# A change to a kernel

A Trainium2 kernel in Tile for eight cores. Each change is traced through the code before it is run; then its result is given, and at the end why.

## The inputs

From the reference program:

~~~python
kernel_name = 'mk_seq_preln_d1_jaxref_r4_b820ba'
~~~

The reference program's inputs, by name, type and shape, before any split over the cores:

~~~text
L0_attn_x: bfloat16 [4, 1024, 256]
L0_attn_wq: bfloat16 [256, 256]
L0_attn_bq: bfloat16 [256]
L0_attn_wk: bfloat16 [256, 256]
L0_attn_bk: bfloat16 [256]
L0_attn_wv: bfloat16 [256, 256]
L0_attn_bv: bfloat16 [256]
L0_attn_wo: bfloat16 [256, 256]
L0_attn_bo: bfloat16 [256]
L0_ffn_wqkv: bfloat16 [2, 256, 1536]
L0_ffn_q_scale: bfloat16 [2, 64]
L0_ffn_k_scale: bfloat16 [2, 64]
L0_ffn_wo: bfloat16 [2, 512, 256]
L0_ffn_ln_g: bfloat16 [2, 256]
L0_ffn_ln_b: bfloat16 [2, 256]
L0_ffn_w1: bfloat16 [2, 256, 1364]
L0_ffn_b1: bfloat16 [2, 1364]
L0_ffn_w2: bfloat16 [2, 682, 256]
L0_ffn_b2: bfloat16 [2, 256]
~~~

## The kernel

This version passes the check below. Parts that the changes do not touch are left out, as marked.

~~~python
import numpy as np
import ml_dtypes
import concourse.bass as bass
import concourse.tile as tile
from concourse import mybir
from concourse.libnrt import (
    PhysicalAddress,
    get_dma_mask_from_physical,
    logical_to_physical_core_id,
)
F32 = mybir.dt.float32
BF = mybir.dt.bfloat16
AF = mybir.ActivationFunctionType
OP = mybir.AluOpType
POOL = mybir.EngineType.Pool
GROUPS = [list(range(8))]
HID = 682
C0 = 32
NT = C0 + 640
LN2 = float(np.log(2.0))
def input_shard_spec():
    hb = "hbm"
    return {
        "L0_attn_x": (("core_a", "core_b"), None, None),
        "L0_attn_wq": (None, hb),
        "L0_attn_wk": (None, hb),
        "L0_attn_wv": (None, hb),
        "L0_attn_bq": (hb,),
        "L0_attn_bk": (hb,),
        "L0_attn_bv": (hb,),
    }
def _bf(a):
    return np.ascontiguousarray(a.astype(np.float32)).astype(ml_dtypes.bfloat16)
def _consts():
# ... lines 35 to 52 left out
    tab = np.tile(tab, (4, 1, 1))
# ... lines 54 to 58 left out
def _peer(arm, rank):
    base = arm.logical - arm.logical % 8
    phys = logical_to_physical_core_id(base + rank, arm.node_id_4, trn_type="TRN2")
    pa = PhysicalAddress.from_phys(phys)
    return pa, get_dma_mask_from_physical(arm.pa.phys, phys)
# ... lines 64 to 77 left out
def _program(tc, ins, outs, consts, pid, par, gp, safe):
    nc = tc.nc
    V, A, P, T, S = nc.vector, nc.scalar, nc.gpsimd, nc.tensor, nc.sync
# ... lines 81 to 84 left out
    cp = es.enter_context(tc.sbuf_pool(name="const", bufs=1))
# ... lines 86 to 91 left out
    def pS():
        return psS.tile([128, 2, 512], F32, name="pS")
    def pm(shape=None, dt=F32):
        return ps3.tile(shape or [128, 512], dt, name="pm", tag="m")
    pq = pm
    A.preload_act_table_set("natural_log_exp_and_others")
    inv = None if safe else gp.tile([128, 128], F32, name="inv")
    xt = cp.tile([128, 8, 256], BF, name="xt")
    xv = x[0].rearrange("(w p) d -> p w d", p=128)
    fix = cp.tile([128, 772], BF, name="fix")
    ident, ones, blk, onec = fix[:, 0:128], fix[:, 128:256], fix[:, 256:260], fix[:, 260:388]
    maskt = fix[:, 388:644]
    causal = fix[:, 644:772]
    wa = cp.tile([128, 3, 2, 128], BF, name="wa")
    for j in range(4):
        S.dma_start(out=xt[:, 2 * j : 2 * j + 2, :], in_=xv[:, 2 * j : 2 * j + 2, :])
    A.dma_start(out=fix[:], in_=d_fix[:, :])
    for i, n in enumerate(("wq", "wk", "wv")):
        A.dma_start(out=wa[:, i], in_=ins["L0_attn_" + n][:, :].rearrange("(c p) d -> p c d", p=128))
    vrow = cp.tile([1, 5120], BF, name="vrow", tag="vg")
# ... lines 112 to 120 left out
    bvb = cp.tile([128, 128], BF, name="bvb")
    P.dma_start(out=bvb[:], in_=ins["L0_attn_bv"][:].unsqueeze(0).to_broadcast([128, 128]))
    hsel = cp.tile([128, 8], F32, name="hsel")
    P.dma_start(out=hsel[:], in_=d_hsel[:, :])
    hm = cp.tile([128, 1], F32, name="hm")
    S.dma_start(out=hm[:], in_=d_hm[bass.ds(pid, 1), :, :].rearrange("o p f -> (o p) f"))
    xo = cp.tile([128, 5, 256], BF, name="xo")
    S.dma_start(out=xo[:, 0, :], in_=x[0, bass.ds(par * 384, 128), :])
# ... lines 129 to 131 left out
    xrow = cp.tile([1, 256], BF, name="xrow")
    S.dma_start(out=xrow[:], in_=x[0, bass.ds(par * 383, 1), :])
    woa = cp.tile([128, 2, 256], BF, name="woa")
    S.dma_start(out=woa[:], in_=ins["L0_attn_wo"][:, :].rearrange("(c p) d -> p c d", p=128))
    wv = cp.tile([128, 2, 2, 512], BF, name="wv")
    wtmp = [cp.tile([128, 2, 1024], BF, name=f"wtmp{l}", tag="wtmp") for l in range(2)]
    wo = cp.tile([128, 2, 4, 256], BF, name="wo")
    w1 = cp.tile([128, 2, 2, 1364], BF, name="w1")
    w2 = cp.tile([128, 2, 6, 256], BF, name="w2")
    tab = cp.tile([128, 4, 640], BF, name="tab")
    S.dma_start(out=tab[:], in_=d_tab[:, :, :])
# ... lines 143 to 146 left out
        S.dma_start(out=wv[:, l], in_=wsrc[:, :, 1024:1536])
        S.dma_start(out=w1[:, l], in_=ins["L0_ffn_w1"][l].rearrange("(c p) d -> p c d", p=128))
        S.dma_start(out=wo[:, l], in_=ins["L0_ffn_wo"][l].rearrange("(c p) d -> p c d", p=128))
# ... lines 150 to 152 left out
        S.dma_start(out=w2[0:42, l, 5], in_=ins["L0_ffn_w2"][l, 640:682, :])
    def col(dst, off, width=128, start=True, stop=True):
        T.matmul(dst, lhsT=vrow[0:1, off : off + width], rhs=onec[0:1, 0:1], start=start, stop=stop)
    ca = cp.tile([128, 2], F32, name="ca")
# ... lines 157 to 159 left out
    V.tensor_scalar(out=ca[:, 0:1], in0=pc[:, 0:1], scalar1=0.25, scalar2=None, op0=OP.mult)
    V.tensor_copy(out=ca[:, 1:2], in_=pc[:, 1:2])
    eps = cp.tile([128, 1], F32, name="eps")
    V.memset(eps[:], 1e-5)
    rb = cp.tile([128, 1], F32, name="rb")
    V.memset(rb[:], 8.0 * LN2)
    mhalf = cp.tile([128, 1], F32, name="mhalf")
    V.memset(mhalf[:], -0.5)
    onew = cp.tile([1, 129], BF, name="onew")
    V.memset(onew[:], 1.0)
    va = cp.tile([128, 8, 8, 17], BF, name="va")
    P.memset(va[:], 1.0)
    zt = cp.tile([128, 2, 1024], BF, name="zt")
    kT = cp.tile([128, 1024], BF, name="kT")
    qv = cp.tile([128, 8, 1024], BF, name="qv", tag="qv")
    def prologue(b):
        for j in (2 * b, 2 * b + 1):
            mv = wk2.tile([128, 2, 2], F32, name="mv")
            for i in range(2):
                st = wk2.tile([128, 6], F32, name="st")
                V.bn_stats(out=st[:], in_=xt[:, 2 * j + i, :])
                V.bn_aggr(out=mv[:, i, :], in_=st[:])
            rs = wk2.tile([128, 2], F32, name="rs")
# ... lines 183 to 185 left out
            for i in range(2):
                z = wk2.tile([128, 256], BF, name="z")
# ... lines 188 to 200 left out
        qt = wk2.tile([128, 512], BF, name="qt")
# ... lines 202 to 207 left out
        for v in range(8):
            V.tensor_scalar(
                out=qv[:, v, b * 512 + near : b * 512 + near + 256], in0=qt[:, near : near + 256],
                scalar1=hsel[:, v : v + 1], scalar2=None, op0=OP.mult,
            )
        for v in range(8):
            P.tensor_scalar(
                out=qv[:, v, b * 512 + far : b * 512 + far + 256], in0=qt[:, far : far + 256],
                scalar1=hsel[:, v : v + 1], scalar2=1.0, op0=OP.mult, op1=OP.mult,
            )
# ... lines 218 to 224 left out
        V.tensor_tensor(
            out=va[:, b * 4 : b * 4 + 4, :, 0:16],
            in0=pv[:].rearrange("p w (h d) -> p w h d", d=16),
            in1=bvb[:].rearrange("p (h d) -> p h d", d=16).unsqueeze(1).to_broadcast([128, 4, 8, 16]),
            op=OP.add,
        )
    ot_own = cp.tile([128, 1024], BF, name="ot_own")
    acc = {}
    def stir(ap, n, rhs=None):
        for _ in range(n):
            T.matmul(ap, lhsT=ident, rhs=fix[:, 0 : ap.shape[-1]] if rhs is None else rhs, start=True, stop=True, skip_group_check=True)
    def warm(n):
        t = pS()
        for i in range(n):
            stir(t[:, i % 2, :], 1)
    def max_a(qi):
        mx = wk2.tile([128, 8], F32, name="mx")
        n = 128 * qi + 128
        for h in range(8):
            s = pS()
            q = qv[:, h, qi * 128 : qi * 128 + 128]
            flat = s[:].rearrange("p j m -> p (j m)")
            for k0 in range(0, n, 512):
                k1 = min(n, k0 + 512)
                T.matmul(flat[:, k0:k1], lhsT=q, rhs=kT[:, k0:k1], start=True, stop=True)
            T.matmul(flat[:, n - 128 : n], lhsT=maskt[:, 128:256], rhs=ident, start=False, stop=True, skip_group_check=True)
            V.tensor_reduce(out=mx[:, h : h + 1], in_=flat[:, 0:n], axis=mybir.AxisListType.X, op=OP.max)
            V.tensor_scalar(
                out=hn[0][:, h // 4, 128 * (h % 4) : 128 * (h % 4) + 128], in0=ident,
                scalar1=mx[:, h : h + 1], scalar2=-1.0, op0=OP.mult, op1=OP.mult,
            )
    def scores_a(qi, kb):
        if safe and kb == qi:
            max_a(qi)
        s = pS()
        for j in range(2):
            T.matmul(
                s[:, j, :].rearrange("p (v q) -> p v q", v=4), lhsT=kT[:, kb * 128 : kb * 128 + 128],
                rhs=qv[:, 4 * j : 4 * j + 4, qi * 128 : qi * 128 + 128], start=True, stop=not safe,
            )
            if safe:
                if qi == kb:
                    T.matmul(
                        s[:, j, :].rearrange("p (v q) -> p v q", v=4), lhsT=ident,
                        rhs=maskt[:, 128:256].unsqueeze(1).to_broadcast([128, 4, 128]), start=False, stop=False,
                    )
                T.matmul(s[:, j, :], lhsT=onec, rhs=hn[0][:, j, 0:512], start=False, stop=True)
        pe = wk4.tile([128, 8, 128], BF, name="pe", tag="pex")
        A.activation(out=pe[:], in_=s[:].rearrange("p j (v q) -> p (j v) q", v=4), func=AF.Exp)
        if qi == kb:
            V.tensor_tensor(out=pe[:], in0=pe[:], in1=causal.unsqueeze(1).to_broadcast([128, 8, 128]), op=OP.min)
        return pe
    def values_a(pe, qi, kb):
        if qi not in acc:
            acc[qi] = (psA.tile([128, 8, 17], F32, name="pa", tag="pa"), [0])
        po, count = acc[qi]
        for h in range(8):
            T.matmul(
                po[:, h, :], lhsT=pe[:, h, :], rhs=va[:, kb, h, :], start=count[0] == 0, stop=count[0] >= 8 * qi,
                skip_group_check=True,
            )
            count[0] += 1
        if count[0] == 8 * (qi + 1):
            finish_a(qi, po)
            del acc[qi]
    def finish_a(qi, po):
        rc = wk2.tile([128, 8], F32, name="rc")[:] if safe else inv[:, 8 * qi : 8 * qi + 8]
        V.reciprocal(out=rc, in_=po[:, :, 16])
        on = wk2.tile([128, 8, 16], BF, name="on")
        V.tensor_tensor(
            out=on[:], in0=po[:, :, 0:16], in1=rc.unsqueeze(2).to_broadcast([128, 8, 16]), op=OP.mult
        )
        op_ = pq([128, 128], BF)
        T.transpose(out=op_[:], in_=on[:].rearrange("p h d -> p (h d)"), identity=ident)
        V.tensor_copy(out=ot_own[:, qi * 128 : qi * 128 + 128], in_=op_[:])
    ot_own = cp.tile([128, 1024], BF, name="ot_own")
    pending = []
    blocks = [(qi, kb) for qi in (3, 2, 0, 4, 1, 5, 6, 7) for kb in [qi] + list(range(qi))]
    def attend_a(n, flush=False):
        for _ in range(n):
            qi, kb = blocks.pop(0)
            pending.append((scores_a(qi, kb), qi, kb))
            if len(pending) > 2:
                values_a(*pending.pop(0))
        while flush and pending:
            values_a(*pending.pop(0))
    ot = cp.tile([128, 2, NT], BF, name="ot")
    P.memset(ot[:, :, 0 : C0 + 128], 0.0)
    def exchange_a(w):
        here = slice(C0 + 128 * w, C0 + 128 * w + 128)
        shared = [ot[:, :, here]]
        if w == 1:
            shared.append(ot[:, :, 0 : C0 + 128])
        with tc.collective(replica_groups=GROUPS, shared_outs=shared, sems=1, alternate_barrier_sems=True) as cc:
            (sem,) = cc.sems
            for arm in tc.SwitchCoreId([POOL]):
                r = arm.logical % 8
                h = r % 2
                def parts(dst):
                    g = w - 1 + 4 * (dst % 2)
                    out_ = [(here, slice(128 * g, 128 * g + 128))]
                    if w == 1 and dst % 2:
                        out_.append((slice(0, C0 + 128), slice(384 - C0, 512)))
                    return out_
                n = 0
                for dst in (r ^ 1, r):
                    pa, mask = _peer(arm, dst)
                    for d, s_ in parts(dst):
                        cc.remote_dma(
                            ot[:, h, d], ot_own[:, s_], remote_sem=sem, pid=pa.pnc, routing_id=pa.rid,
                            dma_engine_mask=mask,
                        )
                    n += _peer_mask(arm, dst, r) * len(parts(r))
                cc.wait_inc(sem, n, acquire=shared)
    lc = []
    rot = cp.tile([128, 2, 2, 2, 2, 640], BF, name="rot", tag="big")
    qsx = cp.tile([1, 2, 2, 2, 4, 32], BF, name="qsx")
    wp = cp.tile([128, 2, 2, 4, 2, 4, 32], BF, name="wp")
    def layer_constants(l):
        if l == 0:
            for i, n in enumerate(("ffn_q_scale", "ffn_k_scale")):
                P.tensor_copy(
                    out=qsx[:, i].rearrange("p l a h d -> p (l a) h d"),
                    in_=vrow[0:1, voff[n] : voff[n] + 128].rearrange("p (g d) -> p g d", d=32)
                    .unsqueeze(2).to_broadcast([1, 4, 4, 32]),
                )
        for c in range(2):
            for ab in range(2):
                V.tensor_copy(
                    out=wp[:, l, c, :, ab],
                    in_=wtmp[l][:, c, :].rearrange("p (g h a d) -> p g h a d", g=4, h=4, a=2)[:, :, :, ab, :],
                )
        if l == 0:
            S.dma_start(
                out=wtmp[1][:], in_=ins["L0_ffn_wqkv"][1].rearrange("(c p) d -> p c d", p=128)[:, :, 0:1024]
            )
        pc = pm([128, 10])
        for i, n in enumerate(("ffn_q_scale", "ffn_k_scale")):
            for ab in range(2):
                T.matmul(
                    pc[:, 2 * i + ab : 2 * i + ab + 1],
                    lhsT=qsx[0:1, i, l, ab].rearrange("p h d -> p (h d)"),
                    rhs=onec[0:1, 0:1], start=True, stop=True,
                )
        for i, n in enumerate(("ffn_ln_g", "ffn_ln_b", "ffn_b2")):
            for c in range(2):
                col(pc[:, 4 + 2 * i + c : 5 + 2 * i + c], voff[n] + l * 256 + c * 128)
        cl = cp.tile([128, 10], F32, name=f"cl{l}")
        V.tensor_copy(out=cl[:], in_=pc[:])
        pb = pm([128, 12])
        for i in range(12):
            o = (i // 6) * HID + (i % 6) * 128
            w = 128 if i % 6 < 5 else 42
            col(pb[0:w, i : i + 1], voff["ffn_b1"] + l * 1364 + o, w)
        b1 = cp.tile([128, 12], F32, name=f"b1{l}")
        for g in range(2):
            V.tensor_copy(out=b1[:, 6 * g : 6 * g + 5], in_=pb[:, 6 * g : 6 * g + 5])
            V.tensor_copy(out=b1[0:42, 6 * g + 5 : 6 * g + 6], in_=pb[0:42, 6 * g + 5 : 6 * g + 6])
        tcs, tss = rot[:, l, 0], rot[:, l, 1]
        for k in range(2):
            for ab in range(2):
                V.tensor_scalar(
                    out=tcs[:, ab, k, :], in0=tab[:, 2 * k, :], scalar1=cl[:, 2 * k + ab : 2 * k + ab + 1], scalar2=None,
                    op0=OP.mult,
                )
                V.tensor_scalar(
                    out=tss[:, ab, k, :], in0=tab[:, 2 * k + 1, :], scalar1=cl[:, 2 * k + 1 - ab : 2 * k + 2 - ab],
                    scalar2=-1.0 if ab == 0 else 1.0, op0=OP.mult, op1=OP.mult,
                )
        lc.append((cl, b1, tcs, tss))
    x1 = cp.tile([128, 2, NT], BF, name="x1")
    u0 = cp.tile([128, 2, NT], BF, name="u0", tag="u")
    def lnorm(*args):
        for _ in lnorm_steps(*args):
            pass
    def lnorm_steps(src, dst, n, runs=1):
        cut = (lambda t: t.rearrange("p (r m) -> p r m", r=runs)) if runs > 1 else (lambda t: t)
        size = "S" if n < 130 else "L"
        room = 129 if n < 130 else 258
        pmn = pm([128, n])
        for c in range(2):
            T.matmul(cut(pmn[:]), lhsT=ones, rhs=src[c], start=c == 0, stop=c == 1)
        yield
        xc = wk2.tile([128, 2, room], BF, name="xc", tag="xc" + size)[:, :, 0:n]
        for c in range(2):
            V.tensor_tensor(out=cut(xc[:, c, :]), in0=src[c], in1=cut(pmn[:]), op=OP.subtract)
        sq = wk2.tile([128, 2, room], BF, name="lsq", tag="lsq" + size)[:, :, 0:n]
        V.tensor_tensor(out=sq, in0=xc, in1=xc, op=OP.mult)
        yield
        cols = [(o, 128) for o in range(n % 128, n, 128)]
        if n % 128:
            cols.append((0, n % 128))
        pvr = pm([128, len(cols)])
        for i, (o, _) in enumerate(cols):
            for c in range(2):
                T.matmul(pvr[:, i : i + 1], lhsT=sq[:, c, o : o + 128], rhs=ones[:, 0:1], start=c == 0, stop=c == 1)
        var = wk2.tile([128, 3], F32, name="var")[:, 0 : len(cols)]
        V.tensor_scalar(out=var, in0=pvr[:], scalar1=1e-5, scalar2=None, op0=OP.add)
        rstd = wk2.tile([128, 3], BF, name="rstd")[:, 0 : len(cols)]
        P.tensor_tensor(out=rstd, in0=var, in1=mhalf[:].to_broadcast([128, len(cols)]), op=OP.pow)
        yield
        prs = pm([128, n])
        for i, (o, m) in enumerate(cols):
            T.matmul(
                prs[:, o : o + m], lhsT=rstd[:, i : i + 1].to_broadcast([128, 128]), rhs=ident[:, 0:m], start=True, stop=True
            )
        yield
        V.tensor_tensor(out=dst, in0=xc, in1=prs[:].unsqueeze(1).to_broadcast([128, 2, n]), op=OP.mult)
    def join_a(w):
        for _ in join_steps(w):
            pass
    def join_steps(w):
        t0, n = (C0 - 1, 129) if w == 0 else (C0 + 128 * w, 128)
        py = pq([128, 2, n])
        bo = voff["attn_bo"]
        for c in range(2):
            for k in range(2):
                T.matmul(
                    py[:, c, :], lhsT=woa[:, k, c * 128 : c * 128 + 128], rhs=ot[:, k, t0 : t0 + n],
                    start=k == 0, stop=False,
                )
            T.matmul(
                py[:, c, :], lhsT=vrow[0:1, bo + c * 128 : bo + c * 128 + 128], rhs=onew[:, 0:n], start=False, stop=False
            )
            if w == 0:
                T.matmul(py[:, c, 0:1], lhsT=xrow[0:1, c * 128 : c * 128 + 128], rhs=onec[0:1, 0:1], start=False, stop=False)
                T.matmul(py[:, c, 1:129], lhsT=xo[:, 0, c * 128 : c * 128 + 128], rhs=ident, start=False, stop=True)
            else:
                T.matmul(py[:, c, :], lhsT=xo[:, w, c * 128 : c * 128 + 128], rhs=ident, start=False, stop=True)
        V.tensor_copy(out=x1[:, :, t0 : t0 + n], in_=py[:])
        yield from lnorm_steps([x1[:, c, t0 : t0 + n] for c in range(2)], u0[:, :, t0 : t0 + n], n)
        if w == 0:
            V.tensor_scalar(
                out=u0[:, :, t0 : t0 + n], in0=u0[:, :, t0 : t0 + n], scalar1=hm[:], scalar2=None, op0=OP.mult
            )
    vb = []
    for i in range(5):
        t = cp.tile([128, 8, 65], BF, name=f"vb{i}")
        P.memset(t[:, :, 64:65], 1.0)
        if i == 0:
            P.tensor_scalar(out=t[:, :, 64], in0=t[:, :, 64], scalar1=hm[:], scalar2=1.0, op0=OP.mult, op1=OP.mult)
        vb.append(t)
    xout = cp.tile([128, 4, 256], BF, name="xout")
    def sh(u, t0, n):
        return [u[:, 0, t0 : t0 + n], u[:, 1, t0 - 1 : t0 - 1 + n]]
    def pair_send(pairs):
        with tc.collective(
            replica_groups=GROUPS, shared_outs=[d for d, _ in pairs], sems=1, alternate_barrier_sems=True
        ) as cc:
            (sem,) = cc.sems
            for arm in tc.SwitchCoreId([POOL]):
                r = arm.logical % 8
                pa, mask = _peer(arm, r ^ 1)
                n = 0
                for d, s_ in pairs:
                    cc.remote_dma(d, s_, remote_sem=sem, pid=pa.pnc, routing_id=pa.rid, dma_engine_mask=mask)
                    n += _peer_mask(arm, r ^ 1, r)
                cc.wait_inc(sem, n, acquire=[d for d, _ in pairs])
    kr = [None] * 5
    uns = [cp.tile([128, 2, NT], BF, name=f"ua{l}") for l in range(2)]
    st = {}
    def proj1(l, u, w):
        for _ in proj1_steps(l, u, w):
            pass
    def proj1_steps(l, u, w):
        k0 = 1 if w == 0 else 0
        h = sh(u, C0 + 128 * w, 128)
        qs_sb = wk5.tile([128, 2, 2, 2, 128], BF, name="qs_sb")
        for k in range(k0, 2):
            pt = pm([128, 2, 2, 128])
            for ab in range(2):
                for hg in range(2):
                    for c in range(2):
                        lt = wp[:, l, c, 2 * k + hg, ab].rearrange("p h d -> p (h d)")
                        T.matmul(pt[:, ab, hg, :], lhsT=lt, rhs=h[c], start=c == 0, stop=c == 1)
            A.copy(out=qs_sb[:, :, k], in_=pt[:])
        yield
        ks = slice(k0, 2)
        sq = wk2.tile([128, 2, 2, 2, 128], BF, name="sq")
        V.tensor_tensor(out=sq[:, :, ks], in0=qs_sb[:, :, ks], in1=qs_sb[:, :, ks], op=OP.mult)
        st[w] = (k0, ks, qs_sb, sq)
    def proj2(l, w, warmers=0, power=False):
        k0, ks, qs_sb, sq = st[w]
        bank = pm()
        stir(bank[:], warmers)
        pss = bank[:, 0:16].rearrange("p (k g h) -> p k g h", k=2, g=2)
        for k in range(k0, 2):
            for hg in range(2):
                for ab in range(2):
                    T.matmul(pss[:, k, hg, :], lhsT=sq[:, ab, k, hg, :], rhs=blk, start=ab == 0, stop=ab == 1)
        rr = wk2.tile([128, 2, 2, 4], F32, name="rr")
        V.tensor_scalar(out=rr[:, ks], in0=pss[:, ks], scalar1=1e-24, scalar2=None, op0=OP.max)
        rbf = wk2.tile([128, 2, 2, 4, 32], BF, name="rbf")
        wide = rbf[:, ks].rearrange("p k g h d -> p (k g h) d")
        n = 8 * (2 - k0)
        x_ = rr[:, ks].rearrange("p k g h -> p (k g h)")
        if power:
            y = wk2.tile([128, 2, 8], F32, name="ry")[:, ks].rearrange("p k h -> p (k h)")
            P.tensor_tensor(out=y, in0=x_, in1=mhalf[:].to_broadcast([128, n]), op=OP.pow)
            P.tensor_copy(out=wide, in_=y.unsqueeze(2).to_broadcast([128, n, 32]))
        else:
            A.activation(out=x_, in_=x_, func=AF.Ln, scale=65536.0)
            A.activation(out=wide, in_=x_.unsqueeze(2).to_broadcast([128, n, 32]), func=AF.Exp, scale=-0.5, bias=rb[:])
        st[w] = (k0, ks, qs_sb, rbf)
    def proj3(l, w):
        for _ in proj3_steps(l, w):
            pass
    def proj3_steps(l, w):
        k0, ks, qs_sb, rbf = st[w]
        cl, b1, tcs, tss = lc[l]
        prb = pm([128, 2, 2, 128], BF)
        for k in range(k0, 2):
            for hg in range(2):
                T.transpose(out=prb[:, k, hg, :], in_=rbf[:, k, hg].rearrange("p h d -> p (h d)"), identity=ident)
        qn = wk2.tile([128, 2, 2, 2, 128], BF, name="qn")
        t1 = wk2.tile([128, 2, 2, 2, 128], BF, name="t1")
        t2 = wk2.tile([128, 2, 2, 2, 128], BF, name="t2")
        qr = wk5.tile([128, 2, 2, 2, 128], BF, name="qr")
        ts_ = slice(128 * w, 128 * w + 128)
        nk = 2 - k0
        for ab in range(2):
            V.tensor_tensor(out=qn[:, ab, ks], in0=qs_sb[:, ab, ks], in1=prb[:, ks], op=OP.mult)
        yield
        for ab in range(2):
            V.tensor_tensor(
                out=t1[:, ab, ks], in0=qn[:, ab, ks],
                in1=tcs[:, ab, ks, ts_].unsqueeze(2).to_broadcast([128, nk, 2, 128]), op=OP.mult,
            )
            (P if ab == 1 and (l == 1 or w > 1) else V).tensor_tensor(
                out=t2[:, ab, ks], in0=qn[:, 1 - ab, ks],
                in1=tss[:, ab, ks, ts_].unsqueeze(2).to_broadcast([128, nk, 2, 128]), op=OP.mult,
            )
        yield
        V.tensor_tensor(out=qr[:, :, ks], in0=t1[:, :, ks], in1=t2[:, :, ks], op=OP.add)
        kr[w] = qr
    def projv(l, u, w):
        h = sh(u, C0 + 128 * w, 128)
        pvv = pm()
        for c in range(2):
            T.matmul(pvv[:], lhsT=h[c], rhs=wv[:, l, c, :], start=c == 0, stop=c == 1)
        A.copy(out=vb[w][:, :, 0:64], in_=pvv[:].rearrange("p (h d) -> p h d", d=64))
    def absent(t):
        T.matmul(
            t.rearrange("p (g m) -> p g m", g=2)[:, :, 0:128], lhsT=onec,
            rhs=nohalo[:].unsqueeze(1).to_broadcast([128, 2, 128]), start=False, stop=False, skip_group_check=True,
        )
    def max_b(l, w):
# ... lines 572 to 584 left out
        mx = wk2.tile([128, 4, 2], F32, name="mxb")
        for hh in range(2):
            for j in range(2):
# ... lines 588 to 590 left out
                for b in range(2):
                    T.matmul(
                        rows[:, :, 128 * b : 128 * b + 128], lhsT=maskt[:, 128 * b : 128 * b + 128],
                        rhs=ident.unsqueeze(1).to_broadcast([128, 2, 128]), start=False, stop=b == 1, skip_group_check=True,
                    )
                V.tensor_reduce(out=mx[:, 2 * hh + j, :], in_=rows, axis=mybir.AxisListType.X, op=OP.max)
# ... lines 597 to 601 left out
    if safe:
        nohalo = cp.tile([128, 128], BF, name="nohalo")
        V.tensor_scalar(out=nohalo[:], in0=onec, scalar1=hm[:], scalar2=-1.0, op0=OP.mult, op1=OP.add)
        V.tensor_scalar(out=nohalo[:], in0=nohalo[:], scalar1=1e9 / 128, scalar2=None, op0=OP.mult)
    def att1(w, warmers=0, pool=False, l=0):
# ... lines 607 to 626 left out
        for hh in range(2):
            for j in range(2):
                for g in range(2):
# ... lines 630 to 632 left out
                    if pool:
                        T.matmul(
                            rows[:, :, 128:256], lhsT=ident, rhs=maskt[:, 128:256].unsqueeze(1).to_broadcast([128, 2, 128]),
                            start=False, stop=True, skip_group_check=True,
                        )
                    elif g == 0:
                        T.matmul(
                            rows, lhsT=ident, rhs=maskt.unsqueeze(1).to_broadcast([128, 2, 256]),
                            start=False, stop=True, skip_group_check=True,
                        )
                if safe:
                    if w == 1:
                        absent(sc[hh][:, j, :])
                    T.matmul(
                        sc[hh][:, j, :].rearrange("p (g b m) -> p g b m", g=2, b=2), lhsT=onec,
                        rhs=hn[l][:, hh, 256 * j : 256 * j + 256].rearrange("p (g m) -> p g m", g=2).unsqueeze(2).to_broadcast([128, 2, 2, 128]),
                        start=False, stop=True, skip_group_check=True,
                    )
            pex = wk4.tile([128, 2, 2, 2, 128], BF, name="pex")
# ... lines 652 to 660 left out
    def att2(w, warmers=0, l=0):
        pexs = st["p", w]
        on = wk2.tile([128, 8, 64], BF, name="onb")
        for g in range(2):
# ... lines 665 to 674 left out
            rc = wk2.tile([128, 4], F32, name="rcb")[:] if safe else inv[:, slot : slot + 4]
            V.reciprocal(out=rc, in_=po[:, :, 64])
            V.tensor_tensor(
                out=on[:, 4 * g : 4 * g + 4, :], in0=po[:, :, 0:64],
                in1=rc.unsqueeze(2).to_broadcast([128, 4, 64]), op=OP.mult,
            )
        st["o", w] = on
    def att3(l, u, w):
        for _ in att3_steps(l, u, w):
            pass
    def att3_steps(l, u, w):
        un = uns[l]
        t0 = C0 + 128 * w
        onf = st["o", w][:].rearrange("p h d -> p (h d)")
        pot = pq([128, 4, 128], BF)
        for c in range(4):
            T.transpose(out=pot[:, c, :], in_=onf[:, c * 128 : c * 128 + 128], identity=ident)
        oT = wk2.tile([128, 4, 128], BF, name="oT")
# ... lines 693 to 695 left out
        py = bank[:].rearrange("p (c t) -> p c t", c=2)
# ... lines 697 to 701 left out
        V.tensor_tensor(out=un[:, :, t0 : t0 + 128], in0=py[:], in1=u[:, :, t0 : t0 + 128], op=OP.add)
    def send_shift(l):
        st["rx", l] = cp.tile([128, 32], BF, name=f"rx{l}")
        pair_send([(st["rx", l][:], uns[l][:, 1, NT - 32 : NT])])
    def shift_in(l):
        V.tensor_scalar(
            out=uns[l][:, 1, C0 + 127 : C0 + 128], in0=st["rx", l][:, 31:32], scalar1=hm[:], scalar2=None, op0=OP.mult
        )
    hn = [cp.tile([128, 2, 514], BF, name=f"hn{l}", tag="hn") for l in range(2)]
    gt = [None, None]
    u2 = cp.tile([128, 2, NT], BF, name="u2", tag="u")
    sres = cp.tile([128, 2, 512], BF, name="sres")
    def keep(n):
        if "first" not in st:
            st["first"] = pS()
        stir(st["first"][:, 0, 0:256], n)
    def fill(n, rhs):
        stir(psA.tile([128, 512], F32, name="pf", tag="pa")[:, 0 : rhs.shape[-1]], n, rhs)
    def hot(n):
        if "hot" not in st:
            st["hot"] = psA.tile([128, 512], F32, name="ph", tag="pa")
        stir(st["hot"][:, 0:256], n)
    CH = [[(0, 258, 126), (258, 256, None)], [(0, 256, 256), (258, 256, 0)]]
    def ffn_norm(l, k):
        for _ in ffn_norm_steps(l, k):
            pass
    def ffn_norm_steps(l, k):
        un, (col0, n, tok) = uns[l], CH[l][k]
        if tok is None:
            src = [
                un[:, c, C0 + 128 - c : C0 + 640 - c].rearrange("p (r m) -> p r m", m=128)[:, 0:4:3, :] for c in range(2)
            ]
        else:
            src = [un[:, c, C0 + 128 + tok - c : C0 + 128 + tok - c + n] for c in range(2)]
        dst = hn[l][:, :, col0 : col0 + n]
        yield from lnorm_steps(src, dst, n, 2 if tok is None else 1)
# ... lines 738 to 742 left out
    def ffn_gate(l, k):
        for i in range(6):
            gate_mm(l, k, i)
            gate_mul(l, k, i)
    def gate_mm(l, k, i, warmers=0):
        cl, b1, _, _ = lc[l]
        col0, m, _ = CH[l][k]
        if gt[l] is None:
            gt[l] = cp.tile([128, 6, 514], BF, name=f"gt{l}", tag="vg")
        n = 128 if i < 5 else 42
        if i == 0 and "first" in st:
            t = st.pop("first")
            banks = [t[:, g, :] for g in range(2)]
        elif i % 3 < 2:
            t = pS()
            banks = [t[:, g, :] for g in range(2)]
        else:
            banks = [psA.tile([128, 512], F32, name="pg", tag="pa")[:]]
            if m > 256:
                banks.append(pm()[:])
        half = [banks[0][0:n, m * g : m * g + m] if m <= 256 else banks[g][0:n, 0:m] for g in range(2)]
        stir(banks[0][:, 0:256], warmers)
        for g in (1, 0):
            o = g * HID + i * 128
            for c in range(2):
                T.matmul(
                    half[g], lhsT=w1[:, l, c, o : o + n], rhs=hn[l][:, c, col0 : col0 + m],
                    start=c == 0, stop=c == 1, skip_group_check=True,
                )
        ge = wk2.tile([128, 258], BF, name="ge")
        A.activation(out=ge[0:n, 0:m], in_=half[1], func=AF.Gelu, bias=b1[0:n, 6 + i : 7 + i])
        st["g", l, k, i] = (half[0], ge)
    def gate_mul(l, k, i):
        half, ge = st["g", l, k, i]
        col0, m, _ = CH[l][k]
        n = 128 if i < 5 else 42
        V.scalar_tensor_tensor(
            out=gt[l][0:n, i, col0 : col0 + m], in0=half, scalar=lc[l][1][0:n, i : i + 1],
            in1=ge[0:n, 0:m], op0=OP.add, op1=OP.mult,
        )
    def ffn_out0(k):
        for _ in ffn_out0_steps(k):
            pass
    def ffn_out0_steps(k):
        col0, m, tok = CH[0][k]
        runs = [(0, m, tok)] if k == 0 else [(128, 128, 384), (0, 126, 0)]
        for c in range(2):
# ... lines 790 to 796 left out
            for p, n, t in runs:
                loc = slice(C0 + 128 + t, C0 + 128 + t + n)
                V.scalar_tensor_tensor(
                    out=u2[:, c, loc], in0=py[:, p : p + n], scalar=lc[0][0][:, 8 + c : 9 + c],
                    in1=uns[0][:, c, loc], op0=OP.add, op1=OP.add,
                )
            if c == 0:
                yield
    def residual():
        for c in range(2):
            A.activation(
                out=sres[:, c, :], in_=x1[:, c, C0 + 128 : NT], func=AF.Identity, bias=lc[1][0][:, 8 + c : 9 + c]
            )
    def residual_add(w):
        p = slice(128 * w, 128 * w + 128)
        P.tensor_tensor(
            out=sres[:, :, p], in0=sres[:, :, p], in1=uns[1][:, :, C0 + 128 + 128 * w : C0 + 256 + 128 * w], op=OP.add
        )
    def ffn_out1(w):
        py = pq([128, 256])
        col0 = (0, 128)[w % 2] + (258, 0)[w // 2]
        for i in range(6):
            n = 128 if i < 5 else 42
            T.matmul(
                py[:], lhsT=gt[1][0:n, i, col0 : col0 + 128], rhs=w2[0:n, 1, i, :], start=i == 0, stop=i == 5
            )
            if i == 0:
                for c in range(2):
                    T.matmul(
                        py[:, c * 128 : c * 128 + 128], lhsT=sres[:, c, w * 128 : w * 128 + 128], rhs=ident,
                        start=False, stop=False, skip_group_check=True,
                    )
        st["y", w] = py
    def store(w, engine):
        if engine is A:
            A.copy(out=xout[:, w, :], in_=st["y", w][:])
        else:
            V.tensor_copy(out=xout[:, w, :], in_=st["y", w][:])
    ov = out[:, :, :].rearrange("b (h w p) d -> p (b h) w d", h=2, p=128)
    def gather(ws):
        with tc.collective(
            replica_groups=GROUPS, shared_outs=[gath[:, :, w] for w in ws], sems=len(ws), alternate_barrier_sems=True
        ) as cc:
            for arm in tc.SwitchCoreId([POOL]):
                r = arm.logical % 8
                pa, mask = _peer(arm, 0)
                for w, sem in zip(ws, cc.sems):
                    cc.remote_dma(
                        gath[:, r, w], xout[:, w], remote_sem=sem, pid=pa.pnc, routing_id=pa.rid, dma_engine_mask=mask
                    )
                if r == 0:
                    for w, sem in zip(ws, cc.sems):
                        cc.wait_inc(sem, sum(_peer_mask(arm, q, 0) for q in range(8)), acquire=[gath[:, :, w]])
        for w in ws:
            (S if w else A).dma_start(out=ov[:, :, w], in_=gath[:, :, w])
    def check_sums():
        lim = gp.tile([128, 4], F32, name="lim")
        mine = gp.tile([128, 2], BF, name="mine")
        V.tensor_reduce(out=lim[:, 0:1], in_=inv[:], axis=mybir.AxisListType.X, op=OP.max)
        V.tensor_reduce(out=lim[:, 1:2], in_=inv[:], axis=mybir.AxisListType.X, op=OP.min)
        V.tensor_scalar(out=lim[:, 2:3], in0=lim[:, 0:1], scalar1=1e25, scalar2=None, op0=OP.is_le)
        V.tensor_scalar(out=lim[:, 3:4], in0=lim[:, 1:2], scalar1=1e-30, scalar2=None, op0=OP.is_ge)
        V.tensor_tensor(
            out=mine[:], in0=lim[:, 2:3].to_broadcast([128, 2]), in1=lim[:, 3:4].to_broadcast([128, 2]), op=OP.mult
        )
        return mine
    def share_sums(mine):
        every = gp.tile([128, 8, 2], BF, name="every")
        with tc.collective(replica_groups=GROUPS, shared_outs=[every[:]], sems=1, alternate_barrier_sems=True) as cc:
            (sem,) = cc.sems
            cc.remote_dma_broadcast_einops(every[:], mine[:], remote_sem=sem, repeat="R p f -> S p R f")
            cc.wait_inc(sem, 16, acquire=[every[:]])
        return every
    def count_bad(every):
        pf = pm([128, 16])
        T.matmul(pf[:], lhsT=onec, rhs=every[:].rearrange("p r f -> p (r f)"), start=True, stop=True)
        tot = gp.tile([1, 2], F32, name="tot")
        V.tensor_reduce(out=tot[:, 0:1], in_=pf[0:1, 0:16:2], axis=mybir.AxisListType.X, op=OP.add)
        bad = gp.tile([1, 1], mybir.dt.int32, name="bad")
        V.tensor_scalar(out=bad[:], in0=tot[:, 0:1], scalar1=-1.0, scalar2=1024.0, op0=OP.mult, op1=OP.add)
        return bad[0:1, 0:1]
    if safe:
        prologue(0)
        prologue(1)
        layer_constants(0)
        layer_constants(1)
        attend_a(36, flush=True)
        for w in range(1, 5):
            exchange_a(w)
        for l, u in ((0, u0), (1, u2)):
            for w in range(5):
                if l == 0:
                    join_a(w)
                proj1(l, u, w)
                proj2(l, w)
                projv(l, u, w)
                proj3(l, w)
                if w:
                    att1(w, l=l)
                    att2(w, l=l)
                    att3(l, u, w)
            send_shift(l)
            shift_in(l)
            if l == 0:
                for k in range(2):
                    ffn_norm(0, k)
                    ffn_gate(0, k)
                    ffn_out0(k)
                rh = cp.tile([128, 2, 160], BF, name="rh")
                pair_send([(rh[:, c, :], u2[:, c, NT - 160 : NT]) for c in range(2)])
                V.tensor_scalar(out=u2[:, :, 0 : C0 + 128], in0=rh[:], scalar1=hm[:], scalar2=None, op0=OP.mult)
        gath = cp.tile([128, 8, 4, 256], BF, name="gath", tag="big")
        for w in range(4):
            S.dma_start(out=gath[:, :, w], in_=xv)
        for k in range(2):
            ffn_norm(1, k)
            ffn_gate(1, k)
        residual()
        for w in (3, 2, 1, 0):
            residual_add(w)
            ffn_out1(w)
            store(w, A)
        gather((3, 2))
        gather((1, 0))
        es.close()
        return None
    manual = lambda: tc.manual_schedule(engines={mybir.EngineType.Activation})
    prologue(0)
    warm(10)
    attend_a(4)
    prologue(1)
    attend_a(3)
    layer_constants(0)
    attend_a(6, flush=True)
    exchange_a(1)
    attend_a(3)
    join_a(0)
    attend_a(1)
    join_a(1)
    attend_a(4, flush=True)
    exchange_a(2)
    proj1(0, u0, 0)
    attend_a(1)
    layer_constants(1)
    attend_a(1)
    proj1(0, u0, 1)
    attend_a(2)
    join_a(2)
    proj2(0, 0)
    projv(0, u0, 0)
    attend_a(3, flush=True)
    exchange_a(3)
    proj2(0, 1)
    proj3(0, 0)
    attend_a(2)
    projv(0, u0, 1)
    proj1(0, u0, 2)
    attend_a(1)
    proj3(0, 1)
    attend_a(1)
    join_a(3)
    attend_a(2)
    proj2(0, 2)
    attend_a(2)
    attend_a(0, flush=True)
    exchange_a(4)
    EN = mybir.EngineType
    ordered = lambda: tc.manual_schedule(engines={EN.Activation, EN.PE, EN.DVE})
    with ordered():
        att1(1)
        p3, p1, j4 = proj3_steps(0, 2), proj1_steps(0, u0, 3), join_steps(4)
        next(p1)
        projv(0, u0, 2)
        next(p3)
        next(p3)
        next(p1, 0)
        hot(4)
        next(j4)
        next(p3, 0)
        hot(4)
        proj2(0, 3)
        next(j4)
        att2(1)
        hot(2)
        next(j4)
        att1(2, 0, True)
        next(j4)
        next(j4, 0)
        o1, p1, p3 = att3_steps(0, u0, 1), proj1_steps(0, u0, 4), proj3_steps(0, 3)
        next(p3)
        next(o1)
        next(p3)
        projv(0, u0, 3)
        next(p1)
        next(p3, 0)
        next(o1, 0)
        next(p1, 0)
        hot(4)
        att1(3, 0, True)
        att2(2)
        proj2(0, 4)
        o2, o3, p3 = att3_steps(0, u0, 2), att3_steps(0, u0, 3), proj3_steps(0, 4)
        n0 = ffn_norm_steps(0, 0)
        projv(0, u0, 4)
        hot(4)
        att2(3)
        next(p3)
        next(o2)
        next(p3)
        next(o2, 0)
        next(o3)
        hot(2)
        next(p3, 0)
        next(o3, 0)
        next(n0)
        att1(4, 0, True)
        next(n0)
        next(n0)
        tick = cp.tile([1, 1], BF, name="tick")
        A.activation(out=tick[:], in_=st["p", 4][1][0:1, 1, 1, 1, 127:128], func=AF.Gelu)
        hot(4)
        next(n0)
        next(n0, 0)
        att2(4)
        a3, nb = att3_steps(0, u0, 4), ffn_norm_steps(0, 1)
        gate_mm(0, 0, 0)
        next(a3)
        gate_mm(0, 0, 1)
        gate_mul(0, 0, 0)
        next(a3, 0)
        gate_mul(0, 0, 1)
        gate_mm(0, 0, 2)
        gate_mm(0, 0, 3)
        gate_mul(0, 0, 2)
        gate_mul(0, 0, 3)
        send_shift(0)
        gate_mm(0, 0, 4)
        gate_mm(0, 0, 5)
        residual()
        gate_mul(0, 0, 4)
        gate_mul(0, 0, 5)
        shift_in(0)
        y0 = ffn_out0_steps(0)
        next(y0)
        next(nb)
        next(nb)
        next(nb)
        next(y0, 0)
        next(nb)
        next(nb, 0)
        proj1(1, u2, 2)
        gate_mm(0, 1, 0)
        gate_mm(0, 1, 1)
        gate_mul(0, 1, 0)
        gate_mul(0, 1, 1)
        gate_mm(0, 1, 2)
        gate_mm(0, 1, 3)
        proj2(1, 2, 0, True)
        gate_mul(0, 1, 2)
        gate_mul(0, 1, 3)
        gate_mm(0, 1, 4)
        gate_mm(0, 1, 5)
        gate_mul(0, 1, 4)
        gate_mul(0, 1, 5)
        proj1(1, u2, 3)
        ffn_out0(1)
        A.preload_act_table_set("natural_log_exp_and_others")
    rh = cp.tile([128, 2, 160], BF, name="rh")
    pair_send([(rh[:, c, :], u2[:, c, NT - 160 : NT]) for c in range(2)])
    st.pop("hot")
    with ordered():
        p1, p2 = proj1_steps(1, u2, 4), proj3_steps(1, 2)
        next(p2)
        next(p1)
        proj2(1, 3)
        next(p2)
        next(p1, 0)
        projv(1, u2, 2)
        next(p2, 0)
        p3 = proj3_steps(1, 3)
        next(p3)
        proj2(1, 4)
        next(p3)
        projv(1, u2, 3)
        p4 = proj3_steps(1, 4)
        next(p3, 0)
        hot(4)
        V.tensor_scalar(out=u2[:, :, 0 : C0 + 128], in0=rh[:], scalar1=hm[:], scalar2=None, op0=OP.mult)
        next(p4)
        p1 = proj1_steps(1, u2, 1)
        att1(3, 0, True, l=1)
        next(p4)
        next(p1)
        next(p4, 0)
        next(p1, 0)
        projv(1, u2, 4)
        p0 = proj1_steps(1, u2, 0)
        next(p0)
        proj2(1, 1)
        next(p0, 0)
        att2(3, l=1)
        att1(4, 0, True, l=1)
        p1 = proj3_steps(1, 1)
        next(p1)
        proj2(1, 0)
        next(p1)
        o3 = att3_steps(1, u2, 3)
        next(o3)
        projv(1, u2, 1)
        next(p1, 0)
        next(o3, 0)
        att2(4, l=1)
        att1(2, 0, True, l=1)
        p0, o4 = proj3_steps(1, 0), att3_steps(1, u2, 4)
        next(p0)
        next(o4)
        next(p0)
        next(p0, 0)
        att1(1, 0, True, l=1)
        att2(2, l=1)
        next(o4, 0)
        send_shift(1)
        projv(1, u2, 0)
        att3(1, u2, 2)
        A.activation(out=tick[:], in_=st["p", 1][1][0:1, 1, 1, 1, 127:128], func=AF.Gelu)
        a3, na, nb = att3_steps(1, u2, 1), ffn_norm_steps(1, 0), ffn_norm_steps(1, 1)
        keep(2)
        next(na)
        keep(3)
        next(na)
        keep(2)
        next(na)
        att2(1, l=1)
        next(na)
        next(a3)
        next(na, 0)
        mine = check_sums()
        gate_mm(1, 0, 0)
        next(a3, 0)
        gate_mm(1, 0, 1)
        gate_mul(1, 0, 0)
        shift_in(1)
        gate_mul(1, 0, 1)
        gate_mm(1, 0, 2)
        next(nb)
        gate_mm(1, 0, 3)
        next(nb)
        gate_mul(1, 0, 2)
        gate_mm(1, 0, 4)
        next(nb)
        gath = cp.tile([128, 8, 4, 256], BF, name="gath", tag="big")
        V.tensor_copy(out=gath[:, 0, :, 0], in_=uns[1][:, 1, C0 + 127 : C0 + 128].to_broadcast([128, 4]))
        for w in (3, 2, 1, 0):
            S.dma_start(out=gath[:, :, w], in_=xv)
        residual_add(3)
        residual_add(2)
        every = share_sums(mine)
        residual_add(1)
        residual_add(0)
        gate_mul(1, 0, 3)
        gate_mm(1, 0, 5)
        gate_mul(1, 0, 4)
        next(nb)
        gate_mul(1, 0, 5)
        next(nb, 0)
        ffn_out1(3)
        store(3, A)
        ffn_out1(2)
        gate_mm(1, 1, 0)
        gate_mm(1, 1, 1)
        gate_mul(1, 1, 0)
        store(2, A)
        gather((3, 2))
        gate_mm(1, 1, 2)
        gate_mul(1, 1, 1)
        gate_mm(1, 1, 3)
        gate_mul(1, 1, 2)
        gate_mm(1, 1, 4)
        gate_mul(1, 1, 3)
        gate_mm(1, 1, 5)
        gate_mul(1, 1, 4)
        gate_mul(1, 1, 5)
        ffn_out1(1)
        store(1, A)
        ffn_out1(0)
        store(0, V)
        bad = count_bad(every)
    gather((1, 0))
    es.close()
    return bad
def _peer_mask(arm, src, dst):
    base = arm.logical - arm.logical % 8
    ps = logical_to_physical_core_id(base + src, arm.node_id_4, trn_type="TRN2")
    pd = logical_to_physical_core_id(base + dst, arm.node_id_4, trn_type="TRN2")
    return bin(get_dma_mask_from_physical(ps, pd)).count("1")
~~~

## The check

Each version is built for the chip and then run in the instruction-level simulator with its race detector on. The run must end, and the outputs must be finite and agree with the reference within bounds. A version can fail by a data race, a semaphore race, a deadlock, NaN or inf, wrong values, a read of memory that it has not written, or a refusal by the build. The simulator fills memory that was never written with NaN and refuses most reads of bytes that still belong to an earlier tile. Tile gives a tile its slot at its first write; tiles of one tag take their slots in the order in which the code first writes them, while other ready work may be reordered; a deadlock over slots is found when the kernel is built.

## Change 1, to the kernel above

~~~diff
--- before.py
+++ after.py
@@ -337,7 +337,7 @@
                     n += _peer_mask(arm, dst, r) * len(parts(r))
                 cc.wait_inc(sem, n, acquire=shared)
     lc = []
-    rot = cp.tile([128, 2, 2, 2, 2, 640], BF, name="rot", tag="big")
+    rot = cp.tile([128, 2, 2, 2, 2, 640], BF, name="rot")
     qsx = cp.tile([1, 2, 2, 2, 4, 32], BF, name="qsx")
     wp = cp.tile([128, 2, 2, 4, 2, 4, 32], BF, name="wp")
     def layer_constants(l):
@@ -465,6 +465,7 @@
             P.tensor_scalar(out=t[:, :, 64], in0=t[:, :, 64], scalar1=hm[:], scalar2=1.0, op0=OP.mult, op1=OP.mult)
         vb.append(t)
     xout = cp.tile([128, 4, 256], BF, name="xout")
+    gath = cp.tile([128, 8, 4, 256], BF, name="gath")
     def sh(u, t0, n):
         return [u[:, 0, t0 : t0 + n], u[:, 1, t0 - 1 : t0 - 1 + n]]
     def pair_send(pairs):
@@ -905,7 +906,6 @@
                 rh = cp.tile([128, 2, 160], BF, name="rh")
                 pair_send([(rh[:, c, :], u2[:, c, NT - 160 : NT]) for c in range(2)])
                 V.tensor_scalar(out=u2[:, :, 0 : C0 + 128], in0=rh[:], scalar1=hm[:], scalar2=None, op0=OP.mult)
-        gath = cp.tile([128, 8, 4, 256], BF, name="gath", tag="big")
         for w in range(4):
             S.dma_start(out=gath[:, :, w], in_=xv)
         for k in range(2):
@@ -972,6 +972,9 @@
         next(p1, 0)
         hot(4)
         next(j4)
+        V.tensor_copy(out=gath[:, 0, :, 0], in_=x1[:, 0, NT - 1 : NT].to_broadcast([128, 4]))
+        for w in (3, 2, 1, 0):
+            S.dma_start(out=gath[:, :, w], in_=xv)
         next(p3, 0)
         hot(4)
         proj2(0, 3)
@@ -1144,10 +1147,6 @@
         gate_mul(1, 0, 2)
         gate_mm(1, 0, 4)
         next(nb)
-        gath = cp.tile([128, 8, 4, 256], BF, name="gath", tag="big")
-        V.tensor_copy(out=gath[:, 0, :, 0], in_=uns[1][:, 1, C0 + 127 : C0 + 128].to_broadcast([128, 4]))
-        for w in (3, 2, 1, 0):
-            S.dma_start(out=gath[:, :, w], in_=xv)
         residual_add(3)
         residual_add(2)
         every = share_sums(mine)
~~~

### Trace

1. The diff, in order.
 - `rot` loses `tag="big"`, so it takes its own slot in pool `const`.
 - `gath` is created once, after `xout`, in `const` without a tag.
 - The safe branch loses its late `gath` tile. Its four loads stay.
 - The fast branch gains, after the third `next(j4)`, a DVE copy from `x1` into `gath` and four `S.dma_start` loads.
 - The same block, fed from `uns[1]`, is removed from before `residual_add(3)`.
 - No PSUM tile, semaphore count or collective call changes.

2. Names and shapes. `gather` reads `gath` from the enclosing scope, now bound earlier. `gath[:, :, w]` is [128, 8, 256], as is `xv`. The copy writes [128, 4] from a broadcast [128, 1], SBUF to SBUF in bf16, which is legal on VectorE.

3. Is `x1[:, 0, NT - 1]` written before the copy? NT-1 = 671. `join_steps(4)` has t0 = 32+512 = 544 and n = 128, covering columns 544..671. Its `V.tensor_copy(out=x1[:, :, t0 : t0 + n], ...)` runs before the first yield of `lnorm_steps`, so the first `next(j4)` emits it. The new copy follows two resumptions later, and Tile tracks the dependency.

4. Does the copy race with the loads? The copy touches element 0 of row 0 for each w. The load for w = 3 overwrites that element, and so on through w = 0. These are write-after-write pairs on one tile, which Tile orders with semaphores. The copy only delays the loads behind `x1`; it leaves no data in the result.

5. Could a peer's send arrive before the initial load on core 0? `gather((3, 2))` declares `gath[:, :, w]` as shared outputs, so the collective's local readiness depends on those earlier writes. Sends then wait for the collective's ready signals. Moving the loads earlier lengthens the gap. The old wait for `rot` readers to release slot `big` goes away together with the sharing, so no reader of `rot` meets a `gath` write.

6. Does unsharing fit? Before, `big` cost max(rot, gath). `rot` is 2·2·2·2·640·2 = 20480 B and `gath` is 8·4·256·2 = 16384 B, so growth is 16384 B per partition.

7. `const` in bytes, rounded to 32:
 - xt 4096, fix 1568, wa 1536, tag vg 10240 (gt 6168 fits in it): 17440.
 - bvb 256, hsel 32, hm 32, xo 2560, xrow 512, woa 1024: 21856.
 - wv 4096, wtmp 4096, wo 4096, w1 10912, w2 6144, tab 5120: 56320.
 - ca, eps, rb, mhalf 128, onew 288, va 2176, zt 4096, kT 2048, qv 16384: 81440.
 - ot_own 2048, ot 2688, rot 20480, qsx 2048, wp 8192: 116896.
 - x1 2688, tag u 2688, vb 5·1056 = 5280, xout 2048, gath 16384, uns 5376: 151360.
 - hn 2080, sres 2048, rh 640, cl, b1 and rx 384, tick 32: 156544.

8. Work pools. Their creation is in lines left out, so the counts 2, 4 and 5 come from the names.
 - One set of `wk2`: mv, st, rs 96; z 512; qt 1024; on 256; xc and lsq 3200; var, rstd 64; sq 2048; rr, ry 128; rbf 1024; qn, t1, t2 6144; onb 1024; oT 1024; ge 544. That is 17088, twice 34176.
 - `wk4`: pex 2048·4 = 8192.
 - `wk5`: qs_sb and qr, 4096·5 = 20480.
 - `gp`: inv 512 plus about 160 = 672.
 - Total 156544+34176+8192+20480+672 = 220064 B.

9. The Trainium skill's SBUF page gives 224 KiB active and about 208 KiB usable after the descriptor scratch, or 212992 B. The kernel issues `P.dma_start`, so the software ring is in use. The total is over by 7072 B. The version before is 220064−16384 = 203680 B, which fits with about 9,200 B left, so the sum agrees with a kernel that builds. Tiles in the unseen lines could only add to it.

10. Could slots be reclaimed early? `const` stays open until `es.close()`, and distinct tags keep distinct slots. `qv`, dead later, still holds its 16384 B because no other printed tile has its tag. Nothing printed gives room back.

11. Weighing: ordering, shapes and first writes all close. The space sum does not, and it is met at allocation, before anything runs. The doubt is the inferred buffer counts and the exact limit: with all 229376 B usable it would fit and pass. The forecast is a build refusal for lack of SBUF.

Verdict before the run: the build refuses it (chance of passing: 29 in 100).

### Result

The version was refused by the build.

~~~text
ValueError: Not enough space for pool "work4" with 8 kb per partition, max_allocated=0 in MemoryType.SB. There was 0.9375 kb per partition left
Pool allocated at kernel.py:107
~~~

## Trying a fix

Step 9 found it. Pool "work4" is step 8's `wk4`, 8 kb; with 0.9375 kb left it is 7232 B short, against step 9's 7072. The unshared `gath` brings 16384 B. A repair must return that while keeping `rot` apart; `qv`, dead after attention, matches it.

~~~diff
--- before.py
+++ after.py
@@ -466,5 +466,5 @@
         vb.append(t)
     xout = cp.tile([128, 4, 256], BF, name="xout")
-    gath = cp.tile([128, 8, 4, 256], BF, name="gath")
+    gath = cp.tile([128, 8, 4, 256], BF, name="gath", tag="qv")
     def sh(u, t0, n):
         return [u[:, 0, t0 : t0 + n], u[:, 1, t0 - 1 : t0 - 1 + n]]
~~~

Both tiles take 16384 B, so the 960 B left become 17344, and "work4" leaves 9152. Every printed read of `qv` is in `max_a` and `scores_a`, traced before the first `gath` write in both branches, so the slot can change hands and Tile orders that write after those reads. The new risk is a left-out user of tag `qv`, or a left-out later read of `qv`, which would deadlock the slot. The explicit tag leaves this open, but it weighs little. Chance of passing: 87 in 100.

The patched version passed the check.

The run confirms that the pools now fit and that sharing the slot closes no cycle; it does not show how left-out lines use tag `qv`, and the patched version was not run on a chip. The patch cures the fault for the check. It gives up loading `gath` before the last read of `qv`. "would deadlock the slot" is too strong: a left-out user of the tag that is finished before `gath` would not. "A repair must return that" is too strong as well: if "work4" is the last pool placed, the 7232 B that it lacked are enough.

## Why change 1 failed

Tiles of one tag share slots sized to the largest of them; tiles of different tags add up while their pool is open. The code's tags and the printed allocator message bear this out for the case. Before the change, `tag="big"` protected these lines: the smaller `gath` lay within the slot that `rot` needs anyway.

On a chip. The build refuses this version, so no program exists and nothing reaches a chip.

The trace in hindsight. The forecast was right, and by the real cause: steps 6 to 9 decided it. Step 1 "after the third `next(j4)`" is false: the new block follows the first `next(j4)`. Step 3 "two resumptions later" is false: zero later; its conclusion holds, since the write of `x1` precedes the first yield. The sums recount, and the shortfall in the message is 160 B more than step 9's, if "work4" is the last pool placed, an order that is not printed. Step 8 guessed the buffer counts from names; the message confirms the total of four buffers for `pex` only. The refusal settles step 11's doubt about the outcome; that not all 229376 B are usable agrees with the skill page but follows from the sums only if the guessed counts hold. Step 10 noted that `qv` is dead later and has its tag to itself among the printed tiles; the patched version passes by using that slot.

To carry over. When a tile leaves a shared tag, add the bytes of its own slot, less what the shared slot shrinks by, to a pool that stays open (for two tiles with one buffer, the smaller tile's bytes) and compare with what the other pools need; look for a slot whose tiles are dead by then and whose size, shared, brings back at least the shortfall, as `qv` does here.
